# A change to a kernel

A Trainium2 kernel in raw Bass. Each change is traced through the code before it is run; then its result is given, and at the end why.

## The inputs

From the reference program:

~~~python
kernel_name = 'mk_seq_preln_d1_jaxref_r4_5e5b03'
~~~

The reference program's inputs, by name, type and shape:

~~~text
L0_attn_hidden_states: float32 [2, 2048, 256]
L0_attn_Wq: float32 [256, 256]
L0_attn_bq: float32 [256]
L0_attn_Wk: float32 [256, 256]
L0_attn_bk: float32 [256]
L0_attn_Wv: float32 [256, 256]
L0_attn_bv: float32 [256]
L0_attn_Wo: float32 [768, 256]
L0_attn_bo: float32 [256]
L0_attn_Wg: float32 [256, 3]
L0_attn_bg: float32 [3]
L0_attn_Wc: float32 [1024, 256]
L0_attn_bc: float32 [256]
L0_attn_Ws: float32 [256, 1]
L0_attn_bs: float32 [1]
L0_ffn_ln1_w: float32 [256]
L0_ffn_ln2_w: float32 [256]
L0_ffn_wqkv: float32 [384, 256]
L0_ffn_wo: float32 [256, 256]
L0_ffn_gate_w: float32 [8, 256]
L0_ffn_w13: float32 [8, 1024, 256]
L0_ffn_w2: float32 [8, 256, 512]
~~~

## The kernel

This version passes the check below. Parts that the changes do not touch are left out, as marked.

~~~python
from contextlib import ExitStack
import concourse.bass as bass
import numpy as np
from concourse import mybir
F32 = mybir.dt.float32
BF16 = mybir.dt.bfloat16
I32 = mybir.dt.int32
U32 = mybir.dt.uint32
ALU = mybir.AluOpType
ACT = mybir.ActivationFunctionType
AX = mybir.AxisListType
P = 128
B, L, H = 2, 2048, 256
C = H // P
T = B * L // P
# ... lines 16 to 21 left out
SCALE = 0.25
# ... lines 23 to 25 left out
E = 8
FFN = 512
NEG = -1e30
class Names(dict):
    def __getattr__(self, name):
        return self[name]
class Chain:
    def __init__(self, eng, sem, base=0):
        self.eng, self.sem, self.base, self.k = eng, sem, base, 0
    def at(self, base):
        self.base, self.k = base, 0
    def link(self, ins, apart=False):
        self.k += 1
        ins.then_inc(self.sem, 1)
        if apart:
            wait_apart(self.eng, self.sem, self.base + self.k)
        else:
            self.eng.wait_ge(self.sem, self.base + self.k)
# ... lines 44 to 47 left out
def build(nc, x, Wq, bq, Wk, bk, Wv, bv, Wo, bo, Wg, bg, Wc, bc, Ws, bs,
          ln1_w, ln2_w, wqkv, wo, gate_w, w13, w2, cos_t, sin_t, out):
    with ExitStack() as whole:
        def sb(name, shape, dt=F32, ctx=whole):
            return ctx.enter_context(nc.sbuf_tensor(name, shape, dt))
        def ps(name, shape, dt=F32, ctx=whole):
            return ctx.enter_context(nc.psum_tensor(name, shape, dt))
        stage_sems = []
        def sem(name):
            stage_sems.append(nc.alloc_semaphore(name=name))
            return stage_sems[-1]
# ... lines 59 to 64 left out
        ones = sb("ones", [P, P])
        x1 = sb("x1", [P, T, H])
        halfpow = sb("halfpow", [P, 1])
        x_rows = x.rearrange("b (t p) h -> p (b t) h", p=P)
        with ExitStack() as layer1:
# ... lines 70 to 82 left out
            GS = sb1("GS", [P, T, 4])
# ... lines 84 to 90 left out
    x_rows, x1, base, xnT, ident, ones, GS = v.x_rows, v.x1, v.base, v.xnT, v.ident, v.ones, v.GS
    G = 4
    with ExitStack() as ctx:
        stats = sb("stats", [P, 2, G, 6], F32, ctx)
        mv = sb("mv", [P, 2, G, 2], F32, ctx)
        rstd = sb("rstd", [P, 2, G], F32, ctx)
# ... lines 97 to 108 left out
            def _(sp):
                def load(i, k):
                    sp.dma_start(x1[:, i * G + k, :], x_rows[:, i * G + k, :]).then_inc(x_in[k], 16)
                for k in range(G):
                    load(0, k)
                with sp.Fori(1, T // G) as i:
                    for k in range(G):
                        sp.wait_ge(x_in[k], 16 * i)
                        load(i, k)
# ... lines 118 to 143 left out
            def _(pool):
                nc.gpsimd.memset(ident[:, :], 0.0).then_inc(const0, 1)
                nc.gpsimd.memset(ones[:, :], 1.0).then_inc(const0, 1)
                nc.gpsimd.memset(v.halfpow[:, :], -0.5).then_inc(const0, 1)
                pool.wait_ge(const0, 3)
                nc.gpsimd.affine_select(out=ident[:, :], in_=ident[:, :], compare_op=ALU.not_equal, fill=1.0,
                                        base=0, pattern=[[-1, P]], channel_multiplier=1).then_inc(const1, 1)
                pool.sem_inc(base_copied, 1)
                with pool.Fori(0, T // G) as i:
                    wait_apart(pool, stats_done, G * i + G)
                    nc.gpsimd.tensor_scalar(rstd[:, 0, :], mv[:, 0, :, 1], 1e-5, None, ALU.add).then_inc(var_eps, 1)
                    pool.wait_ge(var_eps, i + 1)
                    nc.gpsimd.tensor_tensor(rstd[:, 1, :], rstd[:, 0, :], v.halfpow[:, :].to_broadcast([P, G]),
                                            ALU.pow).then_inc(rstd_done, 1)
                    wait_apart(pool, normed, G * i + G)
                    nc.gpsimd.tensor_copy(base[:, bass.ds(i * G, G), :], xf[:, :, :]).then_inc(base_copied, 1)
# ... lines 160 to 209 left out
    base, xnT, ident, ones, GS = v.base, v.xnT, v.ident, v.ones, v.GS
# ... lines 211 to 232 left out
                def _(sp):
                    sp.wait_ge(s32_out, 1)
                    for b in range(B):
                        sp.dma_start(srow[b:b + 1, :].rearrange("a (t n) -> a t n", n=P),
                                     S32[b * TB:(b + 1) * TB, :]).then_inc(srow_in, 16)
                    sp.wait_ge(srow_in, 16 * B)
# ... lines 239 to 364 left out
                def _(pool):
                    nc.gpsimd.iota(iota_i[:, :], pattern=[[1, P]], base=0, channel_multiplier=0).then_inc(iota_in, 1)
                    pool.wait_ge(iota_in, 1)
                    nc.gpsimd.tensor_copy(iota_f[:, :], iota_i[:, :]).then_inc(iota_done, 1)
                    pool.wait_ge(sel_mm, B)
                    for t in list(range(0, TB * B, CT)):
                        last = nc.gpsimd.tensor_tensor(base[:, t:t + CT, :], base[:, t:t + CT, :],
                                                       v.bo_b[:, :].unsqueeze(1).to_broadcast([P, CT, H]), ALU.add)
                        last.then_inc(bo_in, 1)
# ... lines 374 to 522 left out
def stage4(nc, layer, sb, ps, sem, env):
    v = Names(env)
    base, xnT, ident, GS, x1 = v.base, v.xnT, v.ident, v.GS, v.x1
# ... lines 526 to 528 left out
    NK = WIN + HALF
# ... lines 530 to 547 left out
        mv = sb("mv4", [P, 2, 2], F32, ctx)
        rstd = sb("rstd4", [P, 2, 2], F32, ctx)
# ... lines 550 to 560 left out
            def _(pool):
                nc.gpsimd.memset(block_p[:, :, :], 0.0).then_inc(s.zero4, 1)
                for t in range(T):
                    k = t % 2
                    pool.wait_ge(s.z_mv, t + 1)
                    nc.gpsimd.tensor_scalar(rstd[:, k, 0:1], mv[:, k, 1:2], 0.25, 1e-6, ALU.mult, ALU.add).then_inc(s.pow_in, 1)
                    pool.wait_ge(s.pow_in, t + 1)
                    if t >= 2:
                        pool.wait_ge(s.x1_out, t - 1)
                    nc.gpsimd.tensor_tensor(rstd[:, k, 1:2], rstd[:, k, 0:1], v.halfpow[:, :], ALU.pow).then_inc(s.z_rstd, 1)
# ... lines 571 to 745 left out
def stages_layer2(nc, whole, sb, ps, sem, env):
    v = Names(env)
    with ExitStack() as late:
        ln2_b = sb("ln2_b", [P, H], F32, late)
        woT = sb("woT", [P, C, H], F32, late)
# ... lines 751 to 756 stand in the diff
        padf, ntile, ends = (sb(n, [P, E], F32, late) for n in ("padf", "ntile", "ends"))
# ... lines 758 to 764 stand in the diff
            stage6(nc, sb, ps, sem, locals(), v)
            v.free_semaphores()
            w13T = sb("w13T", [P, C, E * 2 * FFN], F32, att)
            w2T = sb("w2T", [P, FFN // P, E * H], F32, att)
# ... lines 769 to 775 stand in the diff
    G = 4
    NQ = T // G
    NP = T // 2
    QK = (NH + NKV) * HD
    with ExitStack() as ctx:
        ln1_b = sb("ln1_b", [P, H], F32, ctx)
        wqkvT = sb("wqkvT", [P, C, QKVW], F32, ctx)
        raw = sb("raw5", [P, 6, H], F32, ctx)
# ... lines 784 to 788 left out
        mv = v.mv5
# ... lines 790 to 796 left out
        pW = ps("pW5", [P, 2, 512], F32, ctx)
# ... lines 798 to 800 left out
        turned, by_cos, by_sin = ([sem(f"q_{n}{k}") for k in range(2)] for n in ("turned", "by_cos", "by_sin"))
        def rotate(eng, ns, side, n):
# ... lines 803 to 808 left out
            src = QKV[:, t, 0:QK].rearrange("p (n d) -> p n d", d=8)
# ... lines 810 to 821 left out
            def _(sp):
                sp.dma_start(ln1_b[:, :], u.ln1_w.partition_broadcast(P)).then_inc(s.ln_in, 16)
                sp.dma_start(raw[:, 0:3, :], u.wqkv.rearrange("(t p) h -> p t h", p=P)).then_inc(s.raw_in, 16)
                sp.dma_start(raw[:, 3:5, :], u.wo.rearrange("(t p) h -> p t h", p=P)).then_inc(s.raw_in, 16)
                sp.dma_start(raw[0:E, 5, :], u.gate_w).then_inc(s.raw_in, 16)
                sp.dma_start(v.ln2_b[:, :], u.ln2_w.partition_broadcast(P)).then_inc(s.small_in, 16)
                sp.dma_start(cosb[:, :, :], u.cos_t.rearrange("(t p) n -> p t n", p=P)).then_inc(s.small_in, 16)
                sp.dma_start(sinb[:, :, :], u.sin_t.rearrange("(t p) n -> p t n", p=P)).then_inc(s.small_in, 16)
# ... lines 830 to 943 left out
CH = L // 512
# ... lines 945 to 993 left out
    before = [x for x, d in zip(items, done) if d <= through[0]]
# ... lines 995 to 1011 left out
class Plan:
    def __init__(self):
        self.before, self.beside = schedule()
# ... lines 1015 to 1018 left out
        self.bank, self.clear, self.count = {}, {}, {}
        counts = {"copied": 0, "mrow_out": 0, "unit_max": 0, "o_put": 0}
        last = [None] * BANKS
# ... lines 1022 to 1031 left out
def stage6(nc, sb, ps, sem, env, base_env):
    v, u = Names(env), base_env
    QKV, ident = v.QKV, u.ident
    plan = Plan()
    NS_ = len(KSTEPS)
    with ExitStack() as ctx:
# ... lines 1038 to 1053 left out
        mrow = sb("mrow", [GRP * 3, L], BF16, ctx)
# ... lines 1055 to 1057 left out
        pO = ps("pO6", [P, 512], F32, ctx)
        pM = ps("pM6", [P, BANKS, 512], F32, ctx)
# ... lines 1060 to 1066 stand in the diff
            for part in range(3):
                at = [n for n in range(NPART) if slots[n] == part]
                now = src if part == 0 else rests[part - 1]
# ... lines 1070 to 1078 left out
        with nc.Block() as block:
            @block.sync
            def _(sp):
                sp.wait_ge(s.ones_in, 1)
                for k in range(CH * NG):
                    par, cols = (k // CH) % 2, slice(512 * (k % CH), 512 * (k % CH) + 512)
                    sp.wait_ge(s.mrow_out, k + 1)
                    if k >= 2:
                        sp.wait_ge(mrow_in[k % 2], 64 * (k // 2))
                    for h in range(GRP):
                        sp.dma_start(QT[ROWS:ROWS + 3, par, h, cols], mrow[3 * h:3 * h + 3, cols]).then_inc(mrow_in[k % 2], 16)
                for n in range(2):
                    sp.wait_ge(mrow_in[n], 32 * CH * NG)
            @block.gpsimd
            def _(pool):
# ... lines 1094 to 1097 left out
                nc.gpsimd.affine_select(out=mask_row[:, 384:512], in_=mask_row[:, 384:512], compare_op=ALU.is_ge, fill=NEG,
                                        base=0, pattern=[[-1, P]], channel_multiplier=1).then_inc(s.masks, 1)
# ... lines 1100 to 1102 left out
                nc.gpsimd.affine_select(out=maskf[:, :], in_=maskf[:, :], compare_op=ALU.is_ge, fill=NEG, base=0,
                                        pattern=[[1, P]], channel_multiplier=-1).then_inc(s.masks, 1)
# ... lines 1105 to 1109 left out
                def prepare(gi):
# ... lines 1111 to 1117 left out
                    if gi >= 1:
                        split_queries(nc.gpsimd, ch, s.kparts, t0, g, [rem[:, r] for r in range(2)])
                        assert ch.k == 10
                def values_in(gi):
                    t0, g = gi // NKV * TB, gi % NKV
                    if gi >= 2:
# ... lines 1124 to 1129 stand in the diff
                    if k >= CH:
# ... lines 1131 to 1133 left out
                    mch.link(nc.gpsimd.tensor_tensor(mrem[:, 0], m, mpart[:, tiles, :, 0], ALU.subtract))
                    mch.link(nc.gpsimd.tensor_copy(mpart[:, tiles, :, 1], mrem[:, 0]))
                    mch.link(nc.gpsimd.tensor_tensor(mrem[:, 1], mrem[:, 0], mpart[:, tiles, :, 1], ALU.subtract))
                    nc.gpsimd.tensor_copy(mpart[:, tiles, :, 2], mrem[:, 1]).then_inc(s.mparts, 1)
                prepare(0)
                values_in(0)
# ... lines 1140 to 1145 stand in the diff
                        values_in(gi)
            @block.tensor
            def _(pe):
                pe.wait_ge(s.masks_b, 2)
                pe.wait_ge(s.ones_in, 1)
                def take(item):
                    if plan.clear[item] is not None:
                        name, count = plan.clear[item]
                        pe.wait_ge(s[name], count)
                    return plan.bank[item]
                def beside(item):
                    kind = item[0]
                    bank = take(item)
                    if kind == "M":
                        k = item[1]
                        pe.wait_ge(s.mparts, k + 1)
                        for j in range(4):
                            src = mpart[:, 4 * (k % CH) + j, :, :].rearrange("p h a -> p (h a)")
# ... lines 1164 to 1167 left out
                    if kind in "KQ":
# ... lines 1169 to 1175 left out
                        for j in range(8):
                            t = 8 * f + j
                            src = Kt[:, t, :] if kind == "K" else Qt[:, t, item[2], :]
# ... lines 1179 to 1276 left out
                def exponential(n, h):
                    gi, c, kt = STEPS[n]
                    lo = max(0, kt - 4 * c) * P
                    p = GRP * n + h
                    if n >= 3 and h == 0:
                        act.wait_ge(s.pv, n - 2)
                    act.wait_ge(s.head_mm, p + 1)
                    nc.scalar.activation(prob[:, n % 3, h, lo:512], pS[:, p % NSC, lo:512], ACT.Exp,
                                         scale=SCALE).then_inc(s.head_exp, 1)
# ... lines 1286 to 1295 left out
            def _(dve):
# ... lines 1297 to 1337 left out
                def chunk_put(k):
# ... lines 1339 to 1344 left out
                    nc.vector.tensor_tensor(
                        QKV[:, t0 + 4 * c:t0 + 4 * c + 4, g * GRP * HD:(g + 1) * GRP * HD].rearrange("p k (h d) -> p k h d", d=HD),
                        o[:, :, :, 0:HD], den[:, :, :].unsqueeze(3).to_broadcast([P, 4, GRP, HD]),
                        ALU.mult).then_inc(s.o_put, 1)
# ... lines 1349 to 1356 left out
                        chunk(CH * gi + c - 1, n)
# ... lines 1358 to 1364 stand in the diff
def stage7(nc, sb, ps, sem, env, base_env):
    v, u = Names(env), base_env
    x1, ident, ones, QKV = u.x1, u.ident, u.ones, v.QKV
    w13T, w2T = v.w13T, v.w2T
    G = 4
    NQ = T // G
    LATE = NQ + 3
    R = 4
    RP = 3
    N1 = E * 2 * FFN // P // 2
# ... lines 1375 to 1395 stand in the diff
        red = sb("red7", [P, 5, G], F32, ctx)
# ... lines 1397 to 1402 left out
        both = sb("both7", [P, 2, G, E], F32, ctx)
        full = sb("full7", [P, E], F32, ctx)
        place = sb("place7", [P, G, E], F32, ctx)
# ... lines 1406 to 1409 left out
        pL = ps("pL7", [P, 8, 2 * G, E], F32, ctx)
# ... lines 1411 to 1420 stand in the diff
        w2v = u.w2.rearrange("e (r p) f -> p (e r) f", p=P)
# ... lines 1422 to 1427 stand in the diff
                def raw_load(n):
                    if n >= R:
                        sp.wait_ge(s.wT_mm, n - R + 1)
                    if n < N1:
                        sp.dma_start(raw[:, n % R, :].rearrange("p (a h) -> p a h", a=2),
                                     w13v[:, n, :, :]).then_inc(raw_in[n % R], 16)
                    else:
# ... lines 1435 to 1459 stand in the diff
                    nc.gpsimd.tensor_scalar(rstd[:, 3, four], rstd[:, 2, four], 1.0 / H, 1e-5, ALU.mult,
                                            ALU.add).then_inc(s.eps2, 1)
# ... lines 1462 to 1472 stand in the diff
                        pool.wait_ge(s.share, q + 1)
                        pool.wait_ge(s.slots, q + 1)
                    for n in range(first, first + count):
                        t, a = G * q + n // 2, n % 2
# ... lines 1477 to 1484 stand in the diff
                pool.wait_ge(s.consts, 3)
                nc.gpsimd.tensor_copy(v.jrow[:, :], v.jrow_i[:, :]).then_inc(s.consts2, 1)
# ... lines 1487 to 1495 stand in the diff
                pool.wait_ge(s.ids_in, 2)
# ... lines 1497 to 1509 stand in the diff
                def turn_attended(i):
                    if i >= 1:
                        pe.wait_ge(s.aT_out, i)
                    for j in range(2):
                        for c in range(C):
                            last = nc.tensor.transpose(pA[:, j, c, :], QKV[:, 2 * i + j, c * P:(c + 1) * P], ident[:, :])
                    last.then_inc(s.aT_mm, 1)
                def project(i):
                    pe.wait_ge(s.aT_out, i + 1)
# ... lines 1519 to 1534 left out
                def logits(i):
# ... lines 1536 to 1548 left out
                def ranks(q):
# ... lines 1550 to 1554 left out
                    if q >= 1:
                        pe.wait_ge(s.place, q)
# ... lines 1557 to 1560 left out
                def total():
                    pe.wait_ge(s.priors, T)
                    pe.wait_ge(s.place, NQ - 1)
                    nc.tensor.matmul(total_at, ones[:, :], full[:, :], start=True, stop=True).then_inc(s.total, 1)
# ... lines 1565 to 1576 stand in the diff
                    for j in range(2):
                        if beat < NQ:
                            turn_attended(2 * beat + j)
                        if 1 <= beat <= NQ:
                            turn_h(2 * (beat - 1) + j)
                        turn_weights(ws[j * quarter:(j + 1) * quarter])
                    for j in range(2):
                        if beat < NQ:
                            project(2 * beat + j)
                        if 1 <= beat <= NQ:
                            logits(2 * (beat - 1) + j)
                        if j == 0:
                            turn_weights(ws[2 * quarter:3 * quarter])
                    if beat == NQ + 1:
                        total()
# ... lines 1592 to 1600 stand in the diff
                        act.wait_ge(s.proj, 2 * i - 2)
                    nc.scalar.copy(aT[:, i % 2], pA[:, :, :, :]).then_inc(s.aT_out, 1)
                def h_out(i):
                    act.wait_ge(s.hT_mm, i + 1)
                    if i >= 2:
# ... lines 1606 to 1618 stand in the diff
                        if t >= 2:
                            act.wait_ge(s.square, t - 1)
                        nc.scalar.activation(junk[:, t % 2, :], QKV[:, t, 0:H], ACT.Square,
                                             accum_out=rstd[:, 2, t:t + 1]).then_inc(s.square, 1)
                def exponential(q):
                    act.wait_ge(s.soft, 2 * q + 2)
                    nc.scalar.activation(pr[:, :, :], pr[:, :, :], ACT.Exp).then_inc(s.ex, 1)
# ... lines 1626 to 1650 stand in the diff
                        squares(beat - 1)
                    weights_out(ws[2 * quarter:3 * quarter])
                    weights_out(ws[3 * quarter:])
# ... lines 1654 to 1667 stand in the diff
                            dve.wait_ge(s.aT_mm, t // 2 + 1)
# ... lines 1669 to 1674 stand in the diff
                def soften(q):
                    four = slice(G * q, G * q + G)
                    dve.wait_ge(s.rstd2, q + 1)
                    dve.wait_ge(s.logits, 2 * q + 2)
                    if q >= 1:
                        dve.wait_ge(s.ex, q)
                    nc.vector.tensor_tensor(lg[:, :, :], logits_at, bc(rstd[:, 4, four]), ALU.mult).then_inc(s.soft, 1)
                    dve.wait_ge(s.soft, 2 * q + 1)
                    route.link(nc.vector.reduce_max(red[:, 0, :], lg[:, :, :], AX.X))
                    nc.vector.tensor_tensor(pr[:, :, :], lg[:, :, :], bc(red[:, 0, :]), ALU.subtract).then_inc(s.soft, 1)
# ... lines 1685 to 1693 left out
                def choose(q):
# ... lines 1695 to 1728 left out
                    nc.vector.tensor_tensor(QKV[:, G * q:G * q + G, H:H + E], picked[:, 0], picked[:, 1],
                                            ALU.add).then_inc(s.share, 1)
                def settle(q):
                    dve.wait_ge(s.ranks, q + 1)
                    dve.wait_ge(s.share, q + 1)
                    nc.vector.scalar_tensor_tensor(out=place[:, :, :], in0=iota8[:, :].unsqueeze(1).to_broadcast([P, G, E]),
                                                   scalar=float(CAP), in1=ranks_at, op0=ALU.mult,
                                                   op1=ALU.add).then_inc(s.place, 1)
                    dve.wait_ge(s.place, q + 1)
                    route.link(nc.vector.tensor_tensor(picked[:, :, :, :], hot[:, q % 2],
# ... lines 1739 to 1772 stand in the diff
    tc.link(nc.vector.reduce_sum(v.ntile[:, :], cmp[:, :, 0:T], AX.X))
    tc.link(nc.vector.tensor_copy(v.ends[:, 0:1], v.ntile[:, 0:1]))
    for e in range(1, E):
        tc.link(nc.vector.tensor_tensor(v.ends[:, e:e + 1], v.ends[:, e - 1:e], v.ntile[:, e:e + 1], ALU.add))
    tc.link(nc.vector.tensor_tensor(cmp[:, :, :], v.jrow[:, :].unsqueeze(1).to_broadcast([P, E, NTAB]),
                                    v.ends[:, :].unsqueeze(2).to_broadcast([P, E, NTAB]), ALU.is_ge))
# ... lines 1779 to 1784 left out
    tc.link(nc.vector.scalar_tensor_tensor(out=v.rowf[:, :], in0=v.ej[:, :], scalar=float(CAP), in1=v.rowf[:, :],
                                           op0=ALU.mult, op1=ALU.add))
# ... lines 1787 to 1790 left out
def stage8(nc, sb, ps, sem, env, base_env):
    v, u = Names(env), base_env
    ident = u.ident
    with ExitStack() as ctx:
        w13T, w2T = v.w13T, v.w2T
        with ExitStack() as c2:
            FC = FFN // P
            R = 4
            LAST = MAXT - 1
# ... lines 1800 to 1809 left out
            tail = carve(R, E + 1).bitcast(I32)
# ... lines 1811 to 1817 left out
            xq_in = [sem(f"m_xq_in{k}") for k in range(R)]
# ... lines 1819 to 1830 stand in the diff
                def _(sp):
                    def load(j, k):
                        row = sp.value_load(v.tile_in[0:1, bass.ds(j, 1)], min_val=0, max_val=E * CAP)
                        sp.dma_start(xq[:, k, :], v.queue[bass.ds(row, P), :]).then_inc(xq_in[k], 16)
                    for k in range(R):
                        load(k, k)
                    with sp.Fori(0, MAXT // R - 1) as i:
                        for k in range(R):
# ... lines 1839 to 1844 stand in the diff
                        wait_apart(pool, xq_in[k], 16 * i + 16)
                        nc.gpsimd.tensor_copy(tail[:, k, :], xq[:, k, H:H + E + 1].bitcast(I32)).then_inc(s.tail_in, 1)
                    def put(j, k, first=False):
                        wait_apart(pool, s.y_out, j + 2)
                        if not first:
# ... lines 1850 to 1856 stand in the diff
                    put(0, 0, first=True)
                    with pool.Fori(0, MAXT // R - 1) as i:
# ... lines 1859 to 1866 stand in the diff
                    def turn(j, k, i):
# ... lines 1868 to 1871 left out
                        last.then_inc(s.x_T, 1)
# ... lines 1873 to 1912 left out
                def _(act):
# ... lines 1914 to 1924 left out
                    def result(j, k, i):
# ... lines 1926 to 1929 left out
                        nc.scalar.activation(y[:, k, :], pY[:, :], ACT.Copy,
                                             scale=share[:, k, bass.ds(e, 1)]).then_inc(s.y_out, 1)
# ... lines 1932 to 1946 left out
                def _(dve):
                    dve.sem_inc(s.gated, 2)
                    dve.sem_inc(s.g_out, 1)
                    def gate(j, k):
                        dve.wait_ge(s.sil, j + 1)
                        nc.vector.tensor_tensor(gg[:, k % 2, :], sil[:, k % 2, :], pH[:, k % 2, 1, :],
                                                ALU.mult).then_inc(s.gated, 1)
                    def turned(j, k):
                        dve.wait_ge(s.g_T, j + 1)
                        nc.vector.tensor_copy(gT[:, k % 2], pG[:, :, :]).then_inc(s.g_out, 1)
                    def step(j, k, i):
                        turned(j, k)
                        if not isinstance(j, int) or j < LAST:
                            gate(j + 1, k + 1)
                    gate(0, 0)
# ... lines 1962 to 1977 stand in the diff
    inv = (1.0 / np.power(np.float32(10000.0), np.arange(0, HD, 2, dtype=np.float32) / np.float32(HD))).astype(np.float32)
    angle = np.arange(L, dtype=np.float32)[:, None] * inv[None, :]
# ... lines 1980 to 1989 left out
        args.append(nc.dram_tensor(name, a.shape, mybir.dt.from_np(a.dtype), kind="ExternalInput").ap())
# ... lines 1991 to 1994 left out
~~~

## The check

Each version is built for the chip and then run in the instruction-level simulator with its race detector on. The run must end, and the outputs must be finite and agree with the reference within bounds. A version can fail by a data race, a semaphore race, a deadlock, NaN or inf, wrong values, a read of memory that it has not written, or a refusal by the build. The simulator fills memory that was never written with NaN and refuses most reads of bytes that still belong to an earlier tile.

## Change 1, to the kernel above

~~~diff
--- before.py
+++ after.py
@@ -751,6 +751,7 @@
         gwT = sb("gwT", [P, C, E], F32, late)
         pad_at = sb("pad_at", [P, E], I32, late)
         mv5 = sb("mv5", [P, T, 2], F32, late)
+        norm1 = sb("norm1", [P, 3, T], F32, late)
         jrow_i = sb("jrow_i", [P, NTAB], I32, late)
         jrow, ej, before, rowf = (sb(n, [P, NTAB], F32, late) for n in ("jrow", "ej", "before", "rowf"))
         steps = sb("steps", [P, T], F32, late)
@@ -758,7 +759,7 @@
         counts = sb("counts", [P, E], F32, late)
         tile_expert, tile_in = (sb(n, [P, NTAB], I32, late) for n in ("tile_expert", "tile_in"))
         queue = nc.dram_tensor("queue", [E * CAP + P, REC], F32).ap()
-        acc = nc.dram_tensor("acc", [B * L + P, H], F32).ap()
+        out_rows = v.out.rearrange("b l h -> (b l) h")
         with ExitStack() as att:
             QKV = sb("QKV", [P, T, QKVW], F32, att)
             stage5(nc, sb, ps, sem, locals(), v)
@@ -769,7 +770,6 @@
             stage7(nc, sb, ps, sem, locals(), v)
             v.free_semaphores()
             stage8(nc, sb, ps, sem, locals(), v)
-        stage9(nc, sb, ps, sem, locals(), v)
 def stage5(nc, sb, ps, sem, env, base_env):
     v, u = Names(env), base_env
     x1, ident, QKV = u.x1, u.ident, v.QKV
@@ -1060,7 +1060,7 @@
         pMb = [pM[:, k, :].bitcast(BF16) for k in range(BANKS)]
         names = ("zero", "masks", "masks_b", "kparts", "vparts", "turn_mm", "copied", "unit_mm", "unit_max", "nmax",
                  "mparts", "m_mm", "mrow_out", "head_mm", "head_exp", "pv", "o_out", "o_mm", "den_out", "o_put",
-                 "vv_init", "ones_in", "qchain", "mchain", "first_chain", "first_copied")
+                 "vv_init", "ones_in", "norm1", "qchain", "mchain", "first_chain", "first_copied")
         s = Names({n: sem("c_" + n) for n in names})
         mrow_in = [sem(f"c_mrow_in{n}") for n in range(2)]
         def split(ns, ch, copied, src, parts, slots, rests):
@@ -1124,6 +1124,15 @@
                         pool.wait_ge(s.pv, NS_ * (gi - 1))
                     at = (NH + NKV) * HD + g * HD
                     nc.gpsimd.tensor_copy(VV[:, gi % 2, :, 0:HD], QKV[:, t0:t0 + TB, at:at + HD]).then_inc(s.vparts, 1)
+                def residual_norm():
+                    eps, rstd, shift = (v.norm1[:, n, :] for n in range(3))
+                    nc.gpsimd.tensor_scalar(eps, v.mv5[:, :, 1], 1e-5, None, ALU.add).then_inc(s.norm1, 1)
+                    nc.gpsimd.tensor_scalar(shift, v.mv5[:, :, 0], -1.0, None, ALU.mult).then_inc(s.norm1, 1)
+                    pool.wait_ge(s.norm1, 2)
+                    nc.gpsimd.tensor_tensor(rstd, eps, u.halfpow[:, :].to_broadcast([P, T]), ALU.pow).then_inc(s.norm1, 1)
+                    pool.wait_ge(s.norm1, 3)
+                    nc.gpsimd.tensor_tensor(shift, shift, rstd, ALU.mult).then_inc(s.norm1, 1)
+                    pool.wait_ge(s.norm1, 4)
                 def maxima_parts(k):
                     tiles = slice(4 * (k % CH), 4 * (k % CH) + 4)
                     pool.wait_ge(s.nmax, k + 1)
@@ -1140,6 +1149,8 @@
                 for k in range(CH * NG):
                     maxima_parts(k)
                     gi = k // CH + 1
+                    if k == 2:
+                        residual_norm()
                     if k % CH == 1 and gi < NG:
                         prepare(gi)
                     if k % CH == 3 and gi < NG:
@@ -1358,7 +1369,7 @@
                 chunk(CH * NG - 1, len(STEPS))
                 chunk_put(CH * NG - 1)
 CAP = B * L + P
-MAXT = 2 * B * L // P + E
+MAXT = 2 * B * L // P + E - 1
 REC = H + 16
 ID = H + E
 NTAB = MAXT + 2
@@ -1375,21 +1386,29 @@
     N2 = E * H // P
     NW = N1 + N2
     with ExitStack() as ctx:
-        mv = v.mv5
         rstd = QKV[:, :, REC + 8:REC + 13].rearrange("p t k -> p k t")
         slots = QKV[:, :, REC + 14:REC + 16].bitcast(I32)
         prior = QKV[:, :, REC + 16:REC + 24]
         xl = sb("xl7", [P, G, H], F32, ctx)
         junk = sb("junk7", [P, 2, H], BF16, ctx)
-        aT = sb("aT7", [P, 2, 2, C, P], F32, ctx)
-        hT = sb("hT7", [P, 2, 2, C, P], F32, ctx)
+        turned = sb("turned7", [P, E * REC], F32, ctx)
+        aT, hT = (turned[:, 4 * C * P * n:4 * C * P * (n + 1)].rearrange("p (i j c n) -> p i j c n", i=2, j=2, c=C)
+                  for n in range(2))
+        padr = turned[:, :].rearrange("p (e w) -> p e w", e=E)
         ln2c = sb("ln2c", [P, C], F32, ctx)
         gws = sb("gws", [P, C, E], F32, ctx)
         raw = sb("raw8", [P, R, 512], F32, ctx)
-        pad = sb("pad_rec", [P, REC], F32, ctx)
         tri = sb("tri", [P, P], F32, ctx)
         iota_i = sb("iota_i7", [P, E], I32, ctx)
         iota8 = sb("iota8", [P, E], F32, ctx)
+        self_i = sb("self_i7", [P, 1], I32, ctx)
+        self_f = sb("self_f7", [P, 1], F32, ctx)
+        absent = sb("absent7", [P, 3, E], F32, ctx)
+        early = w2T[:, :, :].rearrange("p f n -> p (f n)")
+        spare = early[:, 0:E * P].rearrange("p (e n) -> p e n", e=E)
+        column = early[:, E * P:E * P + P]
+        pad = early[:, E * P + 2 * P:E * P + 2 * P + REC]
+        column_i = early[:, E * P + P:E * P + 2 * P].bitcast(I32)
         cmp = xl[:, :, :].rearrange("p g h -> p (g h)")[:, 0:E * NTAB].rearrange("p (e j) -> p e j", e=E)
         lg = sb("lg7", [P, G, E], F32, ctx)
         pr = sb("pr", [P, G, E], F32, ctx)
@@ -1411,10 +1430,10 @@
         pW = ps("pW8", [P, RP, 512], F32, ctx)
         logits_at, ranks_at, total_at = pL[:, 0, 0:G, :], pL[:, 1, 0:G, :], pL[:, 2, 0, :]
         names = ("consts", "consts2", "tri_in", "pad_in", "ids_in", "ln_in", "gw_ready", "prior0",
-                 "eps1", "rstd1", "nmean", "xl", "aT_mm", "aT_out", "proj", "x2", "square", "eps2", "rstd2", "hT_mm",
+                 "xl", "aT_mm", "aT_out", "proj", "x2", "square", "eps2", "rstd2", "hT_mm",
                  "hT_out", "logits", "resid", "h", "soft", "ex", "tops", "indices", "route", "onehot", "priors", "share",
                  "ranks", "place", "slots", "total", "scattered", "acc_in", "wT_mm", "wT_out", "tab_chain", "tab_ready",
-                 "pads_known",                 "padded")
+                 "pads_known", "padded", "pad_consts", "pad_hot", "pad_mm", "pad_small", "pad_zero", "trash_in")
         s = Names({n: sem("r_" + n) for n in names})
         raw_in = [sem(f"r_raw_in{k}") for k in range(R)]
         w13v = u.w13.rearrange("e (r a p) h -> p (e r) a h", a=2, p=P)
@@ -1422,6 +1441,9 @@
         def weights_in(beat):
             per = [4] * NQ + [8, 8, 0]
             return range(sum(per[:beat]), sum(per[:beat + 1]))
+        CUT = 16
+        def bank_of(n):
+            return (n if n < CUT else n + 1) % RP
         with nc.Block() as block:
             @block.sync
             def _(sp):
@@ -1435,25 +1457,20 @@
                         sp.dma_start(raw[:, n % R, :], w2v[:, n - N1, :]).then_inc(raw_in[n % R], 16)
                 sp.dma_start(ln2c[:, :], u.ln2_w.rearrange("(c p) -> p c", p=P), allow_slow_non_contiguous=True).then_inc(s.ln_in, 16)
                 for beat in range(LATE):
+                    if beat == 2:
+                        sp.wait_ge(s.pad_in, 1)
+                        sp.dma_start(v.queue[E * CAP:E * CAP + P, :], pad).then_inc(s.trash_in, 16)
                     for n in weights_in(beat):
                         raw_load(n)
-                sp.wait_ge(s.pad_in, 1)
-                sp.dma_start(v.acc[B * L:B * L + P, :], pad[:, 0:H]).then_inc(s.acc_in, 16)
-                sp.dma_start(v.queue[E * CAP:E * CAP + P, :], pad[:, :]).then_inc(s.acc_in, 16)
-                sp.wait_ge(s.pads_known, 1)
-                for e in range(E):
+                sp.wait_ge(s.pads_known, 2)
+                for e in range(0, E, 2):
                     row = sp.value_load(v.pad_at[0:1, e:e + 1], min_val=0, max_val=E * CAP)
-                    sp.dma_start(v.queue[bass.ds(row, P), :], pad[:, :]).then_inc(s.padded, 16)
-                sp.wait_ge(s.acc_in, 16 * NQ + 32)
+                    sp.dma_start(v.queue[bass.ds(row, P), :], padr[:, e, :]).then_inc(s.padded, 16)
+                sp.wait_ge(s.acc_in, 16 * NQ)
+                sp.wait_ge(s.trash_in, 16)
                 sp.wait_ge(s.padded, 16 * E)
             @block.gpsimd
             def _(pool):
-                def root1(q):
-                    four = slice(G * q, G * q + G)
-                    nc.gpsimd.tensor_scalar(rstd[:, 0, four], mv[:, four, 1], 1e-5, None, ALU.add).then_inc(s.eps1, 1)
-                    pool.wait_ge(s.eps1, q + 1)
-                    nc.gpsimd.tensor_tensor(rstd[:, 1, four], rstd[:, 0, four], u.halfpow[:, :].to_broadcast([P, G]),
-                                            ALU.pow).then_inc(s.rstd1, 1)
                 def root2(q):
                     four = slice(G * q, G * q + G)
                     pool.wait_ge(s.square, G * q + G)
@@ -1462,11 +1479,6 @@
                     pool.wait_ge(s.eps2, q + 1)
                     nc.gpsimd.tensor_tensor(rstd[:, 4, four], rstd[:, 3, four], u.halfpow[:, :].to_broadcast([P, G]),
                                             ALU.pow).then_inc(s.rstd2, 1)
-                def residual(q):
-                    pool.wait_ge(s.x2, G * q + G)
-                    pool.wait_ge(s.xl, G * q + G)
-                    four = slice(G * q, G * q + G)
-                    nc.gpsimd.tensor_tensor(x1[:, four, :], x1[:, four, :], QKV[:, four, 0:H], ALU.add).then_inc(s.resid, 1)
                 def scatter(q, first, count):
                     if first == 0:
                         pool.wait_ge(s.h, G * q + G)
@@ -1477,8 +1489,6 @@
                         nc.gpsimd.indirect_dma_start(
                             out=v.queue[:, :], out_offset=bass.IndirectOffsetOnAxis(ap=slots[:, t, a:a + 1], axis=0),
                             in_=QKV[:, t, 0:REC], in_offset=None).then_inc(s.scattered, 16)
-                root1(0)
-                root1(1)
                 nc.gpsimd.iota(iota_i[:, :], pattern=[[1, E]], base=0, channel_multiplier=0).then_inc(s.consts, 1)
                 nc.gpsimd.memset(tri[:, :], 1.0).then_inc(s.consts, 1)
                 nc.gpsimd.iota(v.jrow_i[:, :], pattern=[[1, NTAB]], base=0, channel_multiplier=0).then_inc(s.consts, 1)
@@ -1487,9 +1497,14 @@
                 nc.gpsimd.tensor_copy(iota8[:, :], iota_i[:, :]).then_inc(s.consts2, 1)
                 nc.gpsimd.affine_select(out=tri[:, :], in_=tri[:, :], compare_op=ALU.is_gt, fill=0.0, base=0,
                                         pattern=[[1, P]], channel_multiplier=-1).then_inc(s.tri_in, 1)
-                nc.gpsimd.memset(pad[:, :], 0.0).then_inc(s.ids_in, 1)
+                nc.gpsimd.iota(column_i, pattern=[[1, P]], base=0, channel_multiplier=0).then_inc(s.pad_consts, 1)
+                nc.gpsimd.iota(self_i[:, :], pattern=[[0, 1]], base=0, channel_multiplier=1).then_inc(s.pad_consts, 1)
+                pool.wait_ge(s.pad_consts, 2)
+                nc.gpsimd.tensor_copy(column, column_i).then_inc(s.pad_consts, 1)
+                nc.gpsimd.tensor_copy(self_f[:, :], self_i[:, :]).then_inc(s.pad_consts, 1)
+                nc.gpsimd.memset(pad, 0.0).then_inc(s.ids_in, 1)
                 pool.wait_ge(s.ids_in, 1)
-                nc.gpsimd.iota(pad[:, ID:ID + 1].bitcast(I32), pattern=[[0, 1]], base=B * L,
+                nc.gpsimd.iota(pad[:, ID:ID + 1].bitcast(I32), pattern=[[0, 1]], base=0,
                                channel_multiplier=1).then_inc(s.pad_in, 1)
                 nc.gpsimd.iota(QKV[:, :, ID:ID + 1].bitcast(I32).rearrange("p t a -> p (t a)"), pattern=[[P, T]], base=0,
                                channel_multiplier=1).then_inc(s.ids_in, 1)
@@ -1497,13 +1512,10 @@
                 for beat in range(1, LATE):
                     if beat >= 3:
                         scatter(beat - 3, 0, 4)
-                    if beat + 1 < NQ:
-                        root1(beat + 1)
+                    if beat <= NQ:
+                        root2(beat - 1)
                     if beat >= 3:
                         scatter(beat - 3, 4, 4)
-                    if beat <= NQ:
-                        root2(beat - 1)
-                        residual(beat - 1)
                 pool.wait_ge(s.scattered, 32 * T)
             @block.tensor
             def _(pe):
@@ -1565,12 +1577,20 @@
                 def turn_weights(ns):
                     for n in ns:
                         pe.wait_ge(raw_in[n % R], 16 * (n // R) + 16)
-                        if n >= RP:
-                            pe.wait_ge(s.wT_out, n - RP + 1)
+                        if n == CUT + RP - 1:
+                            pe.wait_ge(s.pad_small, 1)
+                        elif n >= RP:
+                            pe.wait_ge(s.wT_out, n - RP + (2 if n >= CUT + RP else 1) if n < CUT or n >= CUT + RP else n - RP + 2)
                         for a in range(4):
-                            last = nc.tensor.transpose(pW[:, n % RP, a * P:(a + 1) * P], raw[:, n % R, a * P:(a + 1) * P],
+                            last = nc.tensor.transpose(pW[:, bank_of(n), a * P:(a + 1) * P], raw[:, n % R, a * P:(a + 1) * P],
                                                        ident[:, :])
                         last.then_inc(s.wT_mm, 1)
+                def spare_tokens():
+                    pe.wait_ge(s.pad_hot, E)
+                    pe.wait_ge(s.wT_out, CUT - RP + 1)
+                    for e in range(E):
+                        last = nc.tensor.matmul(pW[:, CUT % RP, e:e + 1], spare[:, e, :], self_f[:, :], start=True, stop=True)
+                    last.then_inc(s.pad_mm, 1)
                 for beat in range(LATE):
                     ws = list(weights_in(beat))
                     quarter = len(ws) // 4
@@ -1592,9 +1612,11 @@
                     if 2 <= beat <= NQ + 1:
                         ranks(beat - 2)
                     turn_weights(ws[3 * quarter:])
+                    if beat == 3:
+                        spare_tokens()
             @block.scalar
             def _(act):
-                acc_rows = v.acc[0:B * L, :].rearrange("(t p) h -> p t h", p=P)
+                token_rows = v.out_rows.rearrange("(t p) h -> p t h", p=P)
                 def attended_out(i):
                     act.wait_ge(s.aT_mm, i + 1)
                     if i >= 2:
@@ -1606,13 +1628,11 @@
                         act.wait_ge(s.logits, i - 1)
                     nc.scalar.copy(hT[:, i % 2], pH[:, :, :, :]).then_inc(s.hT_out, 1)
                 def normal(q):
-                    act.wait_ge(s.nmean, q + 1)
-                    act.wait_ge(s.rstd1, q + 1)
                     if q >= 1:
                         act.wait_ge(s.x2, G * q)
                     for t in range(G * q, G * q + G):
-                        nc.scalar.activation(xl[:, t % G, :], x1[:, t, :], ACT.Identity, bias=mv[:, t, 0:1],
-                                             scale=rstd[:, 1, t:t + 1]).then_inc(s.xl, 1)
+                        nc.scalar.activation(xl[:, t % G, :], x1[:, t, :], ACT.Identity, bias=v.norm1[:, 2, t:t + 1],
+                                             scale=v.norm1[:, 1, t:t + 1]).then_inc(s.xl, 1)
                 def squares(q):
                     act.wait_ge(s.x2, G * q + G)
                     for t in range(G * q, G * q + G):
@@ -1626,25 +1646,33 @@
                 def weights_out(ns):
                     for n in ns:
                         act.wait_ge(s.wT_mm, n + 1)
+                        if n == N1:
+                            act.wait_ge(s.pad_mm, 1)
+                            act.wait_ge(s.trash_in, 16)
                         if n < N1:
                             dst = w13T[:, :, 2 * P * n:2 * P * (n + 1)].rearrange("p c (a n) -> p a c n", a=2)
-                            src = pW[:, n % RP, :].rearrange("p (a c n) -> p a c n", a=2, c=C)
+                            src = pW[:, bank_of(n), :].rearrange("p (a c n) -> p a c n", a=2, c=C)
                         else:
                             m = n - N1
                             dst = w2T[:, :, P * m:P * (m + 1)]
-                            src = pW[:, n % RP, :].rearrange("p (a n) -> p a n", a=4)
+                            src = pW[:, bank_of(n), :].rearrange("p (a n) -> p a n", a=4)
                         nc.scalar.copy(dst, src).then_inc(s.wT_out, 1)
                 for beat in range(LATE):
                     ws = list(weights_in(beat))
                     quarter = len(ws) // 4
+                    if beat == NQ + 1:
+                        act.wait_ge(s.proj, T)
+                        act.wait_ge(s.logits, T // 2)
+                        nc.scalar.activation(turned[:, :], ones[:, 0:1].to_broadcast([P, E * REC]), ACT.Copy,
+                                             scale=0.0).then_inc(s.pad_zero, 1)
                     for j in range(2):
                         if beat < NQ:
                             attended_out(2 * beat + j)
-                        if j == 0 and 2 <= beat <= NQ + 1:
-                            exponential(beat - 2)
                         if 1 <= beat <= NQ:
                             h_out(2 * (beat - 1) + j)
                         weights_out(ws[j * quarter:(j + 1) * quarter])
+                        if j == 0 and 2 <= beat <= NQ + 1:
+                            exponential(beat - 2)
                         if j == 0 and beat < NQ:
                             normal(beat)
                     if 1 <= beat <= NQ:
@@ -1654,14 +1682,13 @@
                     if 2 <= beat <= NQ + 1:
                         q = beat - 2
                         act.wait_ge(s.resid, q + 1)
-                        act.dma_start(acc_rows[:, G * q:G * q + G, :], x1[:, G * q:G * q + G, :]).then_inc(s.acc_in, 16)
+                        act.dma_start(token_rows[:, G * q:G * q + G, :], x1[:, G * q:G * q + G, :]).then_inc(s.acc_in, 16)
+                act.wait_ge(s.pads_known, 2)
+                for e in range(1, E, 2):
+                    row = act.value_load(v.pad_at[0:1, e:e + 1], min_val=0, max_val=E * CAP)
+                    act.dma_start(v.queue[bass.ds(row, P), :], padr[:, e, :]).then_inc(s.padded, 16)
             @block.vector
             def _(dve):
-                def negative_mean(q):
-                    four = slice(G * q, G * q + G)
-                    dve.wait_ge(s.rstd1, q + 1)
-                    nc.vector.scalar_tensor_tensor(out=mv[:, four, 0], in0=mv[:, four, 0], scalar=-1.0,
-                                                   in1=rstd[:, 1, four], op0=ALU.mult, op1=ALU.mult).then_inc(s.nmean, 1)
                 def attended(q):
                     for t in range(G * q, G * q + G):
                         if t % 2 == 0:
@@ -1669,6 +1696,10 @@
                         dve.wait_ge(s.xl, t + 1)
                         dve.wait_ge(s.proj, t - t % 2 + 2)
                         nc.vector.tensor_tensor(QKV[:, t, 0:H], xl[:, t % G, :], pX[:, t % G, :], ALU.add).then_inc(s.x2, 1)
+                def residual(q):
+                    four = slice(G * q, G * q + G)
+                    dve.wait_ge(s.x2, G * q + G)
+                    nc.vector.tensor_tensor(x1[:, four, :], x1[:, four, :], QKV[:, four, 0:H], ALU.add).then_inc(s.resid, 1)
                 def bc(ap):
                     return ap.unsqueeze(2).to_broadcast([P, G, E])
                 route = Chain(dve, s.route)
@@ -1739,34 +1770,56 @@
                                                        place[:, :, :].unsqueeze(1).to_broadcast([P, 2, G, E]), ALU.mult))
                     route.link(nc.vector.reduce_sum(rowsf[:, :, :].rearrange("p k a -> p a k"), picked[:, :, :, :], AX.X))
                     nc.vector.tensor_copy(slots[:, G * q:G * q + G, :], rowsf[:, :, :]).then_inc(s.slots, 1)
+                def spare_hot():
+                    dve.wait_ge(s.pad_consts, 4)
+                    nc.vector.tensor_scalar(absent[:, 0, :], both[:, 0, 0, :], -1.0, 1.0, ALU.mult, ALU.add)
+                    route.link(nc.vector.tensor_scalar(absent[:, 1, :], iota8[:, :], float(CAP), self_f[:, 0:1], ALU.mult,
+                                                       ALU.add))
+                    route.link(nc.vector.tensor_tensor(absent[:, 1, :], absent[:, 1, :], place[:, 0, :], ALU.subtract))
+                    for e in range(E):
+                        nc.vector.tensor_scalar(spare[:, e, :], column, absent[:, 1, e:e + 1], absent[:, 0, e:e + 1],
+                                                ALU.is_equal, ALU.mult).then_inc(s.pad_hot, 1)
+                def spare_out():
+                    dve.wait_ge(s.pad_mm, 1)
+                    nc.vector.tensor_scalar(absent[:, 2, :], pW[:, CUT % RP, 0:E], self_f[:, 0:1], None,
+                                            ALU.subtract).then_inc(s.pad_small, 1)
                 nc.vector.memset(prior[:, 0, :], 0.0).then_inc(s.prior0, 1)
                 dve.wait_ge(s.ln_in, 16)
                 for c in range(C):
                     nc.vector.tensor_scalar(gws[:, c, :], v.gwT[:, c, :], ln2c[:, c:c + 1], None,
                                             ALU.mult).then_inc(s.gw_ready, 1)
-                negative_mean(0)
-                negative_mean(1)
                 for beat in range(LATE):
                     if 2 <= beat <= NQ + 1:
                         soften(beat - 2)
                         records(beat - 2)
                         choose(beat - 2)
+                    if beat == 4:
+                        spare_out()
                     if beat < NQ:
                         attended(beat)
-                    if 1 <= beat and beat + 1 < NQ:
-                        negative_mean(beat + 1)
                     if 2 <= beat <= NQ + 1:
                         settle(beat - 2)
+                    if beat == 2:
+                        spare_hot()
+                    if beat < NQ:
+                        residual(beat)
                 dve.wait_ge(s.total, 1)
                 nc.vector.tensor_copy(v.counts[:, :], total_at).then_inc(s.tab_ready, 1)
                 dve.wait_ge(s.tab_ready, 1)
                 tc = Chain(dve, s.tab_chain)
+                nc.vector.scalar_tensor_tensor(out=v.padf[:, :], in0=iota8[:, :], scalar=float(CAP), in1=v.counts[:, :],
+                                               op0=ALU.mult, op1=ALU.add)
+                dve.wait_ge(s.pad_small, 1)
+                tc.link(nc.vector.scalar_tensor_tensor(out=absent[:, 0, :], in0=v.counts[:, :], scalar=float(P),
+                                                       in1=absent[:, 2, :], op0=ALU.is_lt, op1=ALU.mult))
+                tc.link(nc.vector.tensor_scalar(absent[:, 0, :], absent[:, 0, :], self_f[:, 0:1], None, ALU.add))
+                nc.vector.tensor_copy(v.pad_at[:, :], v.padf[:, :]).then_inc(s.pads_known, 1)
+                dve.wait_ge(s.pad_zero, 1)
+                nc.vector.tensor_copy(padr[:, :, ID:ID + 1].bitcast(I32).rearrange("p e a -> p (e a)"),
+                                      absent[:, 0, :]).then_inc(s.pads_known, 1)
                 tables(nc, tc, v, s, v.counts, iota8, cmp)
 def tables(nc, tc, v, s, counts, iota8, cmp):
     count = counts[:, :]
-    tc.link(nc.vector.scalar_tensor_tensor(out=v.padf[:, :], in0=iota8[:, :], scalar=float(CAP), in1=count,
-                                           op0=ALU.mult, op1=ALU.add))
-    nc.vector.tensor_copy(v.pad_at[:, :], v.padf[:, :]).then_inc(s.pads_known, 1)
     tc.link(nc.vector.tensor_scalar(v.steps[:, :], v.jrow[:, 0:T], float(P), None, ALU.mult))
     tc.link(nc.vector.tensor_tensor(cmp[:, :, 0:T], v.steps[:, :].unsqueeze(1).to_broadcast([P, E, T]),
                                     count.unsqueeze(2).to_broadcast([P, E, T]), ALU.is_lt))
@@ -1819,12 +1872,11 @@
             y_put = sem("m_y_put")
             names = ("x_T", "x_out", "up", "sil", "gated", "g_T", "g_out", "down", "y_out", "tail_in", "y_free")
             s = Names({n: sem("m_" + n) for n in names})
-            assert (MAXT - R) % R == 0
             def steps(eng, step):
-                with eng.Fori(0, MAXT // R - 1) as i:
+                with eng.Fori(0, (LAST - 2) // R) as i:
                     for k in range(R):
                         step(R * i + k + 1, (k + 1) % R, i + (k + 1) // R)
-                for j in range(MAXT - R + 1, MAXT):
+                for j in range((LAST - 2) // R * R + 1, MAXT):
                     step(j, j % R, j // R)
             with nc.Block() as block:
                 @block.sync
@@ -1839,6 +1891,10 @@
                             wait_apart(sp, s.x_T, R * i + k + 1)
                             wait_apart(sp, s.tail_in, R * i + k + 1)
                             load(R * i + k + R, k)
+                    for j in range(MAXT // R * R, MAXT):
+                        sp.wait_ge(s.x_T, j - R + 1)
+                        sp.wait_ge(s.tail_in, j - R + 1)
+                        load(j, j % R)
                 @block.gpsimd
                 def _(pool):
                     def keep(k, i):
@@ -1850,7 +1906,7 @@
                             wait_apart(pool, y_put, 16 * j)
                             pool.sem_inc(s.y_free, 1)
                         nc.gpsimd.indirect_dma_start(
-                            out=v.acc[:, :], out_offset=bass.IndirectOffsetOnAxis(ap=tail[:, k, E:E + 1], axis=0),
+                            out=v.out_rows[:, :], out_offset=bass.IndirectOffsetOnAxis(ap=tail[:, k, E:E + 1], axis=0),
                             in_=y[:, k, :], in_offset=None, compute_op=ALU.add).then_inc(y_put, 16)
                     for k in range(R):
                         keep(k, 0)
@@ -1859,8 +1915,10 @@
                         for k in range(R):
                             put(R * i + k + 1, (k + 1) % R)
                             keep(k, i + 1)
-                    for j in range(MAXT - R + 1, MAXT):
+                    for j in range(MAXT // R * R - R + 1, MAXT):
                         put(j, j % R)
+                        if j + R - 1 >= MAXT // R * R and j + R - 1 < MAXT:
+                            keep((j + R - 1) % R, (j + R - 1) // R)
                     pool.wait_ge(y_put, 16 * MAXT)
                 @block.tensor
                 def _(pe):
@@ -1962,16 +2020,6 @@
                     gate(1, 1)
                     turned(0, 0)
                     steps(dve, step)
-def stage9(nc, sb, ps, sem, env, base_env):
-    v, u = Names(env), base_env
-    put = sem("f_put")
-    with nc.Block() as block:
-        @block.sync
-        def _(sp):
-            out_rows = u.out.rearrange("b l h -> (b l h)").rearrange("(a n) -> a n", a=P)
-            acc_rows = v.acc[0:B * L, :].rearrange("l h -> (l h)").rearrange("(a n) -> a n", a=P)
-            sp.dma_start(out_rows, acc_rows).then_inc(put, 16)
-            sp.wait_ge(put, 16)
 _INS = ["attn_" + n for n in ("hidden_states", "Wq", "bq", "Wk", "bk", "Wv", "bv", "Wo", "bo", "Wg", "bg", "Wc", "bc", "Ws",
                               "bs")] + ["ffn_" + n for n in ("ln1_w", "ln2_w", "wqkv", "wo", "gate_w", "w13", "w2")]
 def rotary_tables():
~~~

### Trace

1. Inventory, in diff order.
 - `norm1` [P,3,T] joins `late`. `acc` and stage9 go, and `out_rows` views `out`.
 - Stage 6 pool gains `residual_norm` at k == 2, with semaphore `norm1`.
 - MAXT goes from 72 to 71, NTAB from 74 to 73.
 - Stage 7 buffers: `turned7` (2176 floats) holds aT, hT and later `padr`. `self_i`, `self_f` and `absent` are new. `early` places spare, column, column_i and pad inside w2T.
 - Stage 7 queues: the trash DMA moves to SP beat 2. Pads are split over SP and ACT. root1 and negative_mean are removed. `residual` moves to DVE. New are `bank_of`, `spare_tokens`, `spare_hot`, `spare_out`, a zeroing ACTIVATE and a later `exponential`.
 - `tables` loses its first two instructions.
 - Stage 8 gets new loop bounds and tails, and accumulates into `out_rows`.

2. Who writes norm1 before `normal` reads it? Pool issues two tensor_scalars (count 2, waited), pow (3, waited), then `shift, shift, rstd` (4, waited). Row 1 is rstd and row 2 is -mean*rstd, the old bias. Stage 7 reads after stage 6's block. Old stage 7 took raw mean and variance from `mv5`, so no earlier stage altered them. `u.halfpow` has the same source as before.

3. Weight banks, RP = 3, CUT = 16. n=13, 14, 15 use banks 1, 2, 0; 16, 17, 18, 19 use 2, 0, 1, 2. The conditional groups as `(n-RP+...) if (n<CUT or n>=CUT+RP) else n-RP+2`.
 - n=16 waits 15 (copy of 14, bank 2). n=17 waits 16 (copy of 15, bank 0).
 - n=18 waits pad_small for bank 1.
 - n=19 waits 18, one more than the 17 it needs.
 - n=47 waits 46, again one more.
 `spare_tokens` writes bank 1 after wT_out >= 14, the copy of 13. No bank is overwritten early.

4. Can this cycle?
 - PE beat 3 ends on pad_hot 8, from DVE beat 2, which needs only settle(0), i.e. ranks(0) of PE beat 2.
 - DVE beat 4 reaches `spare_out` after soften(2) and choose(2). These need logits 6 (PE beat 3) and exponential(2) (ACT beat 4).
 - That exponential now follows weights_out(16). PE turns 16 before it stops at n=18.
 - n=18 then gets pad_small. n=19 needs the copy of 17, made in ACT's j=1 section.
 - Beat 8: n=32 and 33 wait 31 and 32, and n=36 waits 35, the copy of 34, after exponential(6), whose logits come from PE beat 7.
 No cycle.

5. Eight `start=True` matmuls share bank 1. The Trainium skill's PSUM page says first_mm clears bits and leaves data. Each group is one complete matmul in its own column, so eight results remain. DVE reads after pad_mm, and PE returns to the bank only after pad_small.

6. w2T as scratch: spare is 0..1023, column 1024..1151, column_i 1152..1279, pad 1280..1551, inside 8192 floats. The first overwrite is n = N1 = 32, after `act.wait_ge(s.pad_mm, 1)` and `trash_in`. Column readers are ordered through pad_consts, pad_hot and pad_mm; pad's reader is the trash DMA itself. SP's beat 2 wait on pad_in rests on Pool's early instructions, which have no late dependency.

7. `turned7`: aT and hT use 2048 floats of 2176. Zeroing in beat 9 waits proj 32 and logits 16, so all PE reads are over. DVE writes the ID words only after pad_zero and raises pads_known to 2, the value both DMA issuers await. ACT issues four pads and SP four; 16*8 is the whole sum of `padded`, so no partial mixture meets it.

8. Is the pad arithmetic right? For token p of tile 0, `place` is e*CAP + rank, so absent row 1 is e*CAP + p - place = p - rank, the count of absent tokens before p. Masked by 1 - both, the matmul gives row m the m-th absent token. If count < 128, the 128 - count needed pads do not exceed the absent tokens of tile 0. If count >= 128, real rows in a partial last tile have rank >= 128 and so lie outside tile 0, and pads use p. Hence indices in a used tile are unique, as the DMA page demands for accumulate-add. Trash ids are 0..127, unique too. Pad shares are zero, so y is zero. The writing lines of `both` are left out; slot 0 for q=0 matches `hot[:, q % 2]`.

9. Same-engine reads: absent row 0 is written with no increment, but two linked DVE instructions stand between it and its use. padf likewise has two linked ones before pad_at. The VectorE page says a semaphore or an intervening op removes the stale read. The two pointer scalars are both F32.

10. Residual on DVE: it waits its own x2, and `attended` already waited for xl, ACT's read of x1. records(q) comes two beats later, so QKV is not yet altered. ACT's output DMA waits resid q+1. Pool's root2(q) precedes DVE's soften(q) in dependency, and scatter(b-3) needs only DVE beat b-1.

11. MAXT 71: sizes sum to 64*128, so eight ceilings give at most 71 tiles.
 - steps: Fori of 17 covers 1..68, the tail 69 and 70. A lookahead of two from 68 reaches 70. PE's guard lines are left out.
 - SP: 0..3, Fori of 16 gives 4..67, tail 68..70 waiting 65..67.
 - Pool: put 0, then 1..64; keeps reach 67; tail puts 65..70, with keeps 68, 69, 70 after puts 65, 66, 67. keep(0,17) waits 288 = 16*18 loads of slot 0. put(65) waits y_put 16*65, which frees tail slot 0. The end wait is 16*71.

12. Output ordering: acc_in reaches 128 for eight ACT DMAs and SP waits for it before stage 8. Each accumulate waits for the previous one by `wait_apart(pool, y_put, 16 * j)`. Ids lie in 0..4095, inside out_rows.

13. Space: stage 7 trades 8192+1088 bytes for 8704, and adds 384 for norm1 and about 104 for small tiles. On these numbers stage 7 does not grow; stages 5, 6 and 8 gain 384 bytes and their totals cannot be formed.

14. Weighing: no fault was found. Residual risk is in hidden guards, the 384 bytes, and PSUM conflicts in the shared pL bank. The riskiest new access is the accumulate straight into `out` with pad ids naming real tokens; the `absent` arithmetic together with the y_put wait closes it. The forecast is a pass.

Verdict before the run: it passes the check (chance of passing: 82 in 100).

### Result

The version passed the check. It also gave the right result on a Trainium2 chip.

## Why change 1 passed

A near version deadlocked:

~~~text
DeadlockException: Deadlock detected!
simulate(): machine quiescent with 16 timeline(s) still parked — deadlock:
  Core 0: PE waits for DVE, DVE waits for PE.
  The program has branches, so an instruction said to be still to come may never run.
  Core 0: PE is stuck at I-20781 (Matmult, kernel.py:1585): r_pad_small (Sem145) is 0 and must be >= 1. DVE I-21876 (TensorScalarPtr, kernel.py:1784) would add 1, but comes 9 instructions after I-21860, where DVE is stuck.
[cut]
~~~

From that version to this one:

~~~diff
--- before.py
+++ after.py
@@ -1794,4 +1794,6 @@
                         records(beat - 2)
                         choose(beat - 2)
+                    if beat == 4:
+                        spare_out()
                     if beat < NQ:
                         attended(beat)
@@ -1802,6 +1804,4 @@
                     if beat < NQ:
                         residual(beat)
-                    if beat == 4:
-                        spare_out()
                 dve.wait_ge(s.total, 1)
                 nc.vector.tensor_copy(v.counts[:, :], total_at).then_inc(s.tab_ready, 1)
~~~

The fragile place is beat 4, where n=18 takes pW bank 1 only after `pe.wait_ge(s.pad_small, 1)`. On PE that turn follows `project(8)` and `logits(6)` but precedes `project(9)`, `logits(7)` and `ranks(2)`.

DVE's `attended(4)` covers tiles 16 to 19. At t = 18 it waits `dve.wait_ge(s.proj, t - t % 2 + 2)`, that is 20, which needs `project(9)`. `settle(2)` likewise needs `ranks(2)`.

The passing version calls `spare_out()` before `attended(beat)`. It then needs only work obtainable before the turn of n=18: `soften(2)` takes logits 6 from PE beat 3, `exponential(2)` follows the copy of 16, and pad_mm was raised at the end of PE beat 3.

The near version called it after `attended`, `settle` and `residual`. Its message shows the cycle: PE waits with `r_pad_small (Sem145) is 0`, and the DVE instruction that would add 1 comes 9 instructions after the one where DVE is stuck. The printed part of the message does not name DVE's wait; likely it is the proj wait for t = 18. The deciding rule comes from code and message: each engine meets its waits in program order, so the increment must precede every DVE wait on later PE work. The near version on a chip: not run.

The trace in hindsight. Step 4 decided it: it walked `spare_out` back through soften(2), choose(2) and logits 6 to PE work before n=18. It did not state the converse, that `attended(4)` and `settle(2)` lie behind n=18, so the position of the call was checked but its importance not named.

One false claim, in step 4: `spare_hot` "needs only settle(0)". It also follows `attended(2)`, whose last tiles wait proj 12, and it waits `pad_consts` 4. PE beat 2 supplies proj 12, so the conclusion stands.

Step 8 rested on unseen writes of `both`, and step 11 on unseen PE guards. The pass settles those, the space doubt of step 13 and, together with the right chip result, gives no sign of the pL conflict that step 14 left open.

To carry over. When a side computation borrows a PSUM bank and PE waits for its release in mid-beat, check that the releasing instruction stands on its own engine before every wait that needs PE work issued after that point.
